# Conditioned transformer block: gated linear attention and a top-one expert layer

A Trainium2 kernel in raw Bass, and a series of changes to it. Each change is traced through the code, then its result is given.

The kernel walks `NBLK` blocks of `T * P` rows, and `run_steps` overlaps three phases: one step projects block i, attends block `i - PER` and routes block `i - PER - 1`. SP loads inputs and weights, the Tensor engine fills the PSUM banks, and the Scalar and Vector engines normalise, split values into high and low parts, and choose an expert for each row. Pool computes powers and low parts, and scatters each block's `rows` into `dispatched` at `slot_no`. Then `run_experts` takes the `E` experts through pairs of buffers indexed by `y`, and Pool scatters `res[y]` into `out` at `token_at[y]`. Semaphores carry the order between engines and between dependent instructions of one engine; most compute counts begin at `START` and are awaited through `n()`, while each DMA adds 16.

## The inputs

The reference program's inputs, by name, type and shape:

~~~text
L0_attn_x: float32 [4, 2048, 256]
L0_attn_Wq: float32 [256, 256]
L0_attn_Wk: float32 [256, 256]
L0_attn_Wv: float32 [256, 256]
L0_attn_Wu: float32 [256, 256]
L0_attn_Wo: float32 [256, 256]
L0_ffn_Wg: float32 [256, 16]
L0_ffn_w1: float32 [16, 256, 1024]
L0_ffn_w2: float32 [16, 1024, 256]
L0_c: float32 [4, 256]
L0_wmod: float32 [256, 1536]
~~~

## The kernel

This version passes the check below. Parts that the changes do not touch are left out, as marked.

~~~python
from contextlib import ExitStack
import concourse.bass as bass
from concourse import mybir
ALU = mybir.AluOpType
ACT = mybir.ActivationFunctionType
AX = mybir.AxisListType
F32 = mybir.dt.float32
F32R = mybir.dt.float32r
BF16 = mybir.dt.bfloat16
U32 = mybir.dt.uint32
P = 128
START = 2
def n(count):
    return count + START
def adaln_block_kernel(nc, x, w_kvuq, w_o, w_gate, w_experts, c_t, w_mod, out):
    NBLK, _, XW = x.shape
    D = w_o.shape[2]
    H = D // P
    T = XW // D
    BLK = T * P
    NB = c_t.shape[2]
    PER = NBLK // NB
    E = w_gate.shape[2]
    EW = w_experts.shape[2]
    F = EW // (2 * H)
    NF = F // P
    CAP = (NBLK * BLK + E - 1) // E
    HEAD = 16
    NH = D // HEAD
    ROW = 2 * D + 8
    GATE0, TOKEN = 2 * D, 2 * D + NB
    FAR = 65536.0
    LN_EPS, RMS_FLOOR = 1e-5, 1e-12
    assert CAP == BLK and H == 2 and T == 4 and PER == 4 and D % HEAD == 0
    dispatched = nc.dram_tensor("dispatched_dram", [E * CAP, ROW], F32, kind="Internal").ap()
    slots = dispatched.rearrange("(e p t) w -> e p (t w)", p=P, t=T)
    out_blocks = out.rearrange("(i p t) d -> i p (t d)", p=P, t=T)
    with ExitStack() as ctx:
        def sem(name):
            return ctx.enter_context(nc.semaphore(name))
        bank = [ctx.enter_context(nc.psum_tensor(f"bank{i}", [P, 512], F32)) for i in range(8)]
        X = bank[0:2]
        KV = bank[2:4]
        UB, KVSUM = bank[4], bank[5]
        O = bank[6:8]
        Y = [[UB, KVSUM], O]
        def sb(name, shape, dt=F32, stack=ctx):
            return stack.enter_context(nc.sbuf_tensor(name, shape, dt))
# ... lines 49 to 54 left out
        def asb(name, shape, dt=F32):
            return sb(name, shape, dt, attention)
# ... lines 57 to 75 left out
        GA, SB, CB = range(3)
# ... lines 77 to 177 left out
        stats2_done, mv2_done, var2_done, xc_done, h2_done = (
            sem(s) for s in ("stats2_done", "mv2_done", "var2_done", "xc_done", "h2_done"))
        route_step, shifted_done, chosen_done, slot_step, slots_done = (
            sem(s) for s in ("route_step", "shifted_done", "chosen_done", "slot_step", "slots_done"))
        e_lo_done, f_lo_done, w_lo_done, factor_step, scaled_done, token_done = (
            sem(s) for s in ("e_lo_done", "f_lo_done", "w_lo_done", "factor_step", "scaled_done", "token_done"))
        stats1_seen, stats2_seen, scatter_turn = (
            sem(s) for s in ("stats1_seen", "stats2_seen", "scatter_turn"))
        rstd1_done, h_lo_done, q_lo_done, rstd2_done, res_done = (
            sem(s) for s in ("rstd1_done", "h_lo_done", "q_lo_done", "rstd2_done", "res_done"))
        block = ctx.enter_context(nc.Block())
        def run_steps(eng, step, batch_end, last):
            step(0, 0, 0, p1=True, p2=False, p3=False, ahead=True)
            with eng.Fori(1, PER) as r:
                step(r, 0, r, p1=True, p2=False, p3=False, ahead=True)
            batch_end(0)
            step(PER, 1, 0, p1=True, p2=True, p3=False, ahead=True)
            with eng.Fori(1, NB - 1) as b:
                with eng.Fori(1, PER) as r:
                    step(b * PER + r, b, r, p1=True, p2=True, p3=True, ahead=True)
                batch_end(b)
                step(b * PER + PER, b + 1, 0, p1=True, p2=True, p3=True, ahead=True)
            with eng.Fori(1, PER - 1) as r:
                step(r + (NB - 1) * PER, NB - 1, r, p1=True, p2=True, p3=True, ahead=True)
            step(NBLK - 1, NB - 1, PER - 1, p1=True, p2=True, p3=True, ahead=False)
            batch_end(NB - 1)
            with eng.Fori(0, PER) as r:
                step(r + NBLK, NB, r, p1=False, p2=True, p3=True, ahead=False)
            last(NBLK - 1)
        def run_experts(eng, body, last):
            body(0, 0, 0, False, True)
            body(1, 0, 1, True, True)
            with eng.Fori(1, E // 2 - 1) as pair:
                body(2 * pair, pair, 0, True, True)
                body(2 * pair + 1, pair, 1, True, True)
            body(E - 2, E // 2 - 1, 0, True, True)
            body(E - 1, E // 2 - 1, 1, True, False)
            last(E - 1, E // 2 - 1, 1)
        def start_counts(eng, *sems):
            for s in sems:
                eng.sem_inc(s, START)
        @block.sync
        def _(sp):
            sp.dma_start(xa[:, :, :], x[0]).then_inc(x_in, 16)
            sp.dma_start(q_ring[:, 0:2, :, :], w_kvuq).then_inc(weights_in, 16)
            sp.dma_start(w_raw[:, 0:H * 6 * D], w_mod).then_inc(weights_in, 16)
            sp.dma_start(wo[:, :, :], w_o).then_inc(weights_in, 16)
            sp.wait_ge(rows_zero, 1)
            def zero_slots(s):
                for e in range(PER):
                    sp.dma_start(slots[s * PER + e], rows[:, :, :]).then_inc(zeros_out, 16)
            def load_x(i):
                sp.wait_ge(xn_done, n(i))
                sp.dma_start(xa[:, :, :], x[i]).then_inc(x_in, 16)
            def swap_x1(j, more):
                sp.wait_ge(x1_done, n(2 * j + 2))
                sp.dma_start(out_blocks[j], x1[:, :, :]).then_inc(x1_out, 16)
                if more:
                    sp.dma_start(xr[:, :, :], x[j + 1]).then_inc(xr_in, 16)
            with sp.Fori(0, PER) as s:
                load_x(s + 1)
                zero_slots(s)
            sp.dma_start(xr[:, :, :], x[0]).then_inc(xr_in, 16)
            with sp.Fori(PER, NBLK - 1) as s:
                load_x(s + 1)
                swap_x1(s - PER, True)
            sp.wait_ge(mod_done, n(2 * NB))
            sp.dma_start(w_raw[:, :], w_experts[0]).then_inc(w_in, 16)
            with sp.Fori(NBLK - 1 - PER, NBLK - 1) as j:
                swap_x1(j, True)
            swap_x1(NBLK - 1, False)
            sp.wait_ge(x1_out, 16 * NBLK)
            sp.wait_ge(rows_out, 16 * (NBLK * T + 1))
            sp.dma_start(got[0][:, :, :], slots[0]).then_inc(got_in[0], 16)
            sp.dma_start(got[1][:, :, :], slots[1]).then_inc(got_in[1], 16)
            def load_w(e):
                sp.wait_ge(w_hi_out, n(4 * e))
                sp.wait_ge(w_lo_done, n(4 * e))
                sp.dma_start(w_raw[:, :], w_experts[e]).then_inc(w_in, 16)
            def load_rows(e, y):
                sp.wait_ge(res_done, n(e - 1))
                sp.dma_start(got[y][:, :, :], slots[e]).then_inc(got_in[y], 16)
            load_w(1)
            with sp.Fori(1, E // 2) as pair:
                load_w(2 * pair)
                load_rows(2 * pair, 0)
                load_w(2 * pair + 1)
                load_rows(2 * pair + 1, 1)
            sp.wait_ge(res_out, 16 * (E * T + 1))
        @block.gpsimd
        def _(pool):
            start_counts(pool, rstd1_done, h_lo_done, q_lo_done, rstd2_done, res_done)
            pool.dma_start(c_raw[:, :, :], c_t).then_inc(res_out, 16)
            pool.dma_start(wg[:, :, :], w_gate).then_inc(rows_out, 16)
            nc.gpsimd.memset(rows[:, :, :], 0.0).then_inc(rows_zero, 1)
            nc.gpsimd.memset(ident[:, :], 0.0).then_inc(tri_made, 1)
            nc.gpsimd.memset(tri[:, :], 1.0).then_inc(tri_made, 1)
            nc.gpsimd.memset(head_mask[:, :], 1.0 / HEAD).then_inc(tri_made, 1)
            nc.gpsimd.memset(row_onehot[:, :, :], 0.0).then_inc(tri_made, 1)
            pool.wait_ge(tri_made, 4)
            nc.gpsimd.affine_select(out=ident[:, :], in_=ident[:, :], compare_op=ALU.not_equal, fill=1.0,
                                    base=0, pattern=[[-1, P]], channel_multiplier=1).then_inc(consts_pool, 1)
            per_half = [[-HEAD, P // HEAD], [0, HEAD]]
            nc.gpsimd.affine_select(out=head_mask[:, :], in_=head_mask[:, :], compare_op=ALU.is_ge, fill=0.0,
                                    base=0, pattern=per_half, channel_multiplier=1).then_inc(tri_made, 1)
            pool.wait_ge(tri_made, 5)
            nc.gpsimd.affine_select(out=head_mask[:, :], in_=head_mask[:, :], compare_op=ALU.is_ge, fill=0.0,
                                    base=HEAD - 1, pattern=[[HEAD, P // HEAD], [0, HEAD]],
# ... lines 286 to 289 left out
            nc.gpsimd.iota(rank[:, :], pattern=[[-1, E]], base=E, channel_multiplier=0,
                           allow_small_or_imprecise_dtypes=True).then_inc(consts_pool, 1)
            nc.gpsimd.iota(token_no[:, :], pattern=[[1, T]], base=-int(FAR), channel_multiplier=T,
                           allow_small_or_imprecise_dtypes=True).then_inc(consts_pool, 1)
            nc.gpsimd.affine_select(out=before[:, :], in_=tri[:, :], compare_op=ALU.is_gt, fill=0.0,
# ... lines 295 to 297 left out
            def rstd_first(i):
                pool.wait_ge(var1_done, n(i + 1))
                nc.gpsimd.tensor_tensor(rstd1[:, :], var1[:, :], exponent[:, :], ALU.pow).then_inc(rstd1_done, 1)
            def low_part(i):
                for c in range(H):
                    pool.wait_ge(h_hi_done, n(2 * i + c + 1))
                    nc.gpsimd.tensor_tensor(h_lo[:, c, :], h32[:, c, :], h_hi[:, c, :],
                                            ALU.subtract).then_inc(h_lo_done, 1)
            pool.wait_ge(consts_dve, 1)
            rstd_first(0)
            low_part(0)
            def step(i, b, r, p1, p2, p3, ahead):
                j, k = i - PER, i - PER - 1
                if p2:
                    for c in range(H):
                        pool.wait_ge(q_hi_done, n(2 * j + c + 1))
                        nc.gpsimd.tensor_tensor(q_lo[:, c, :], q_ring[:, r, c, :], q_hi[:, c, :],
                                                ALU.subtract).then_inc(q_lo_done, 1)
                if p3:
                    rstd_second(k)
                if ahead:
                    rstd_first(i + 1)
                    low_part(i + 1)
                if p3:
                    scatter_rows(k)
            def rstd_second(k):
                pool.wait_ge(var2_done, n(k + 1))
                nc.gpsimd.tensor_tensor(rstd2[:, :], var2[:, :], exponent[:, :], ALU.pow).then_inc(rstd2_done, 1)
            def scatter_rows(k):
                pool.wait_ge(slots_done, n(k + 1))
                pool.wait_ge(x1_copied, n(k + 1))
                pool.wait_ge(zeros_out, 16 * E)
                pool.wait_ge(rows_out, 16 * (T * k + 1))
                pool.sem_inc(scatter_turn, 1)
                for t in range(T):
                    nc.gpsimd.indirect_dma_start(
                        dispatched, bass.IndirectOffsetOnAxis(ap=slot_no[:, t:t + 1], axis=0),
                        rows[:, t, :], None, bounds_check=E * CAP - 1, oob_is_err=False).then_inc(rows_out, 16)
            def last(k):
                rstd_second(k)
                scatter_rows(k)
            run_steps(pool, step, lambda b: None, last)
            def finish(e, pair, y):
                pool.wait_ge(scaled_done, n(e + 1))
                pool.wait_ge(got_in[y], 16 * (pair + 1))
                nc.gpsimd.tensor_tensor(res[y][:, :, :], res[y][:, :, :], got[y][:, :, D:2 * D],
                                        ALU.add).then_inc(res_done, 1)
                pool.wait_ge(token_done, n(e + 1))
                pool.wait_ge(res_done, n(e + 1))
                pool.wait_ge(x1_out, 16 * NBLK)
                pool.wait_ge(res_out, 16 * (T * e + 1))
                pool.sem_inc(scatter_turn, 1)
                for t in range(T):
                    nc.gpsimd.indirect_dma_start(
                        out, bass.IndirectOffsetOnAxis(ap=token_at[y][:, t:t + 1], axis=0),
                        res[y][:, t, :], None, bounds_check=NBLK * BLK - 1, oob_is_err=False).then_inc(res_out, 16)
            def body(e, pair, y, prev, nxt):
                if prev:
                    finish(e - 1, pair if y else pair - 1, 1 - y)
            run_experts(pool, body, finish)
        @block.scalar
        def _(act):
            start_counts(act, h_scaled, kv_hi_out, u_out, q_out, sq_out, rms_out, gt_hi_out, x1_copied,
                         h2t_out, prob_out, e_hi_out, f_hi_out, w_hi_out, factor0_out)
            act.wait_ge(weights_in, 16 * 3)
            act.wait_ge(res_out, 16)
            nc.scalar.activation(c_silu[:, :, :], c_raw[:, :, :], ACT.Silu).then_inc(c_ready, 1)
            for c in range(H):
                nc.scalar.activation(w4_hi[:, c, :], q_ring[:, c, :, :].rearrange("p h w -> p (h w)"),
                                     ACT.Copy).then_inc(w4_hi_done, 1)
            def scale_h(i):
                for c in range(H):
                    act.wait_ge(h_turned, n(2 * i + c + 1))
                    act.wait_ge(h_lo_done, n(2 * i))
                    act.wait_ge(mod_t_read, 2)
                    nc.scalar.activation(h32[:, c, :], X[c][:, :], ACT.Identity, bias=shift1[:, c, bass.ds(i, 1)],
                                         scale=scale1[:, c, bass.ds(i, 1)]).then_inc(h_scaled, 1)
            def kv_high(i, t):
                act.wait_ge(kv_done, n(4 * i + t + 1))
                act.wait_ge(kv_summed, n(4 * i + t - 1))
                nc.scalar.activation(k_hi[t % 2][:, :], KV[t % 2][:, 0:D], ACT.Relu)
                nc.scalar.activation(v2[t % 2][:, :, 0:P], KV[t % 2][:, D:2 * D].rearrange("p (c w) -> p c w", c=H),
                                     ACT.Copy).then_inc(kv_hi_out, 1)
            def silu_u(i, r, pr):
                act.wait_ge(u_done, n(2 * i + pr + 1))
                nc.scalar.activation(u_ring[:, r, 2 * pr:2 * pr + 2, :].rearrange("p t d -> p (t d)"),
                                     UB[:, :], ACT.Silu).then_inc(u_out, 1)
            def copy_x1(k):
                act.wait_ge(x1_done, n(2 * k + 2))
                act.wait_ge(rows_out, 16 * (T * k + 1))
                act.wait_ge(zeros_out, 16 * E)
                nc.scalar.activation(rows[:, :, D:2 * D], x1[:, :, :], ACT.Copy).then_inc(x1_copied, 1)
            def keep_h2t(k):
                for c in range(H):
                    act.wait_ge(h2_turned, n(2 * k + c + 1))
                    act.wait_ge(logits_done, n(k))
                    nc.scalar.activation(h2t[:, c, :], X[c][:, :], ACT.Copy).then_inc(h2t_out, 1)
            def exp_logits(k):
                act.wait_ge(shifted_done, n(k + 1))
                act.wait_ge(slots_done, n(k))
                nc.scalar.activation(prob[:, :, :], below_top[:, :, :], ACT.Exp).then_inc(prob_out, 1)
# ... lines 399 to 442 left out
            def last(k):
                copy_x1(k)
                keep_h2t(k)
                exp_logits(k)
            run_steps(act, step, lambda b: None, last)
            def split_w(e, y, piece):
                act.wait_ge(w_in, 16 * (e + 1))
                act.wait_ge(y_part, n(NF * (e - 1)))
                part = slice(piece * EW // 4, (piece + 1) * EW // 4)
                nc.scalar.activation(w_hi[y][:, part], w_raw[:, part], ACT.Copy).then_inc(w_hi_out, 1)
            def rows_high(e, y):
                for c in range(H):
                    act.wait_ge(e_turned, n(2 * e + c + 1))
                    act.wait_ge(hid_done, n(NF * (e - 1)))
                    nc.scalar.activation(e_hi[y][:, c, :], X[c][:, :], ACT.Copy).then_inc(e_hi_out, 1)
# ... lines 458 to 483 left out
        def _(dve):
            start_counts(dve, stats1_done, mv1_done, var1_done, xn_done, h_hi_done, kv_lo_done, q_hi_done,
# ... lines 486 to 488 left out
                         e_lo_done, f_lo_done, w_lo_done, factor_step, scaled_done, token_done, mod_read)
            nc.vector.memset(exponent[:, :], -0.5).then_inc(consts_dve, 1)
            nc.vector.memset(ones[:, :], 1.0).then_inc(consts_dve, 1)
            nc.vector.memset(seen[:, :], 0.0).then_inc(consts_dve, 1)
            def norm_stats_first(i):
                dve.wait_ge(x_in, 16 * (i + 1))
                for t in range(T):
                    ins = nc.vector.bn_stats(stats1[:, t, :], xa[:, t, :])
                ins.then_inc(stats1_done, 1)
                dve.wait_ge(stats1_done, n(i + 1))
                dve.sem_inc(stats1_seen, 1)
                for t in range(T):
                    ins = nc.vector.bn_aggr(mv1[:, t, :], stats1[:, t, :])
                ins.then_inc(mv1_done, 1)
                dve.wait_ge(mv1_done, n(i + 1))
                nc.vector.tensor_scalar(var1[:, :], mv1[:, :, 1], LN_EPS, None, ALU.add).then_inc(var1_done, 1)
            def normalise_first(i):
                dve.wait_ge(rstd1_done, n(i + 1))
                dve.wait_ge(h_turned, n(2 * i))
                for t in range(T):
                    ins = nc.vector.tensor_scalar(xn[:, t, :], xa[:, t, :], mv1[:, t, 0:1], rstd1[:, t:t + 1],
                                                  ALU.subtract, ALU.mult)
                ins.then_inc(xn_done, 1)
            def h_high(i):
                for c in range(H):
                    dve.wait_ge(h_scaled, n(2 * i + c + 1))
                    dve.wait_ge(q_done, n(2 * i))
                    nc.vector.tensor_copy(h_hi[:, c, :], h32[:, c, :]).then_inc(h_hi_done, 1)
# ... lines 517 to 529 left out
            nc.vector.tensor_scalar(scale1[:, :, :].rearrange("p c (b r) -> p c b r", r=PER),
                                    by_row[:, 1, :, :].unsqueeze(3).to_broadcast([P, H, NB, PER]),
                                    1.0, None, ALU.add).then_inc(mod_t_read, 1)
            h_high(0)
            def kv_low(i, t):
                dve.wait_ge(kv_hi_out, n(4 * i + t + 1))
                nc.vector.scalar_tensor_tensor(out=k_lo[t % 2][:, :], in0=KV[t % 2][:, 0:D], scalar=0.0,
                                               in1=k_hi[t % 2][:, :], op0=ALU.max, op1=ALU.subtract)
                nc.vector.tensor_tensor(v2[t % 2][:, :, P:2 * P],
                                        KV[t % 2][:, D:2 * D].rearrange("p (c w) -> p c w", c=H),
                                        v2[t % 2][:, :, 0:P], ALU.subtract).then_inc(kv_lo_done, 1)
            def batch_end(b):
# ... lines 542 to 548 left out
                dve.wait_ge(att_kv_step, n(3 * b + 1))
                nc.vector.tensor_tensor(kv_a[:, :, :], kv_a[:, :, :], kv_b[:, :, :], ALU.add).then_inc(att_kv_step, 1)
                dve.wait_ge(att_kv_step, n(3 * b + 2))
                nc.vector.tensor_copy(kv_hi[:, :, :], kv_a[:, :, :]).then_inc(att_kv_step, 1)
# ... lines 553 to 564 left out
            def make_mods():
                guards = 0
                for b in range(NB):
                    for half in range(2):
                        dve.wait_ge(mod_done, n(2 * b + half + 1))
                        g_psum, s_psum = (O[half][:, 0:D], O[half][:, D:2 * D]) if half == 0 else (
                            O[half][:, D:2 * D], O[half][:, 0:D])
                        g_out = gb_all[:, b, :] if half else mods[:, b, GA, :]
                        if guards:
                            dve.wait_ge(g_guard, guards)
                        nc.vector.tensor_scalar(g_size, g_psum, 0.25, None, ALU.max)
                        nc.vector.tensor_scalar(g_sign, g_psum, 0.0, 2.0, ALU.is_ge,
                                                ALU.mult).then_inc(g_guard, 1)
                        nc.vector.tensor_scalar(mods[:, b, CB if half else SB, :], s_psum,
                                                1.0 if half else 0.0, None, ALU.add).then_inc(mod_read, 1)
                        dve.wait_ge(g_guard, guards + 1)
                        nc.vector.scalar_tensor_tensor(out=g_size, in0=g_psum, scalar=-1.0, in1=g_size,
                                                       op0=ALU.mult, op1=ALU.max).then_inc(g_guard, 1)
                        dve.wait_ge(g_guard, guards + 2)
                        nc.vector.scalar_tensor_tensor(out=g_out, in0=g_sign, scalar=-1.0, in1=g_size,
                                                       op0=ALU.add, op1=ALU.mult).then_inc(g_guard, 1)
                        guards += 3
            def norm_stats_second(k):
                dve.wait_ge(x1_done, n(2 * k + 2))
                for t in range(T):
                    ins = nc.vector.bn_stats(stats2[:, t, :], x1[:, t, :])
                ins.then_inc(stats2_done, 1)
                dve.wait_ge(stats2_done, n(k + 1))
                dve.sem_inc(stats2_seen, 1)
                for t in range(T):
                    ins = nc.vector.bn_aggr(mv2[:, t, :], stats2[:, t, :])
                ins.then_inc(mv2_done, 1)
                dve.wait_ge(mv2_done, n(k + 1))
                nc.vector.tensor_scalar(var2[:, :], mv2[:, :, 1], LN_EPS, None, ALU.add).then_inc(var2_done, 1)
                for t in range(T):
                    ins = nc.vector.scalar_tensor_tensor(out=xc[:, t, :], in0=x1[:, t, :], scalar=mv2[:, t, 0:1],
                                                         in1=mods[:, row_of(k), CB, :], op0=ALU.subtract, op1=ALU.mult)
                ins.then_inc(xc_done, 1)
            def row_of(k):
                return k // PER
            def modulate(k):
                dve.wait_ge(rstd2_done, n(k + 1))
                dve.wait_ge(xc_done, n(k + 1))
                dve.wait_ge(rows_out, 16 * (T * k + 1))
                dve.wait_ge(zeros_out, 16 * E)
                for t in range(T):
                    ins = nc.vector.scalar_tensor_tensor(out=rows[:, t, 0:D], in0=xc[:, t, :], scalar=rstd2[:, t:t + 1],
                                                         in1=mods[:, row_of(k), SB, :], op0=ALU.mult, op1=ALU.add)
                ins.then_inc(h2_done, 1)
            ROUTE = 10
            def wide(ap):
                return ap.unsqueeze(2).to_broadcast([P, T, E])
            def shift_logits(k):
                dve.wait_ge(logits_done, n(k + 1))
                logits = O[0][:, 0:T * E].rearrange("p (t e) -> p t e", t=T)
                nc.vector.tensor_reduce(top[:, :], logits, AX.X, ALU.max).then_inc(route_step, 1)
                dve.wait_ge(route_step, n(ROUTE * k + 1))
                nc.vector.tensor_tensor(below_top[:, :, :], logits, wide(top[:, :]), ALU.subtract).then_inc(shifted_done, 1)
            def choose(k):
                dve.wait_ge(prob_out, n(k + 1))
                nc.vector.tensor_reduce(ptop[:, :], prob[:, :, :], AX.X, ALU.max).then_inc(route_step, 1)
                nc.vector.tensor_reduce(psum_[:, :], prob[:, :, :], AX.X, ALU.add).then_inc(route_step, 1)
                dve.wait_ge(route_step, n(ROUTE * k + 2))
                nc.vector.tensor_tensor(is_top[:, :, :], prob[:, :, :], wide(ptop[:, :]),
                                        ALU.is_equal).then_inc(route_step, 1)
                dve.wait_ge(route_step, n(ROUTE * k + 4))
                nc.vector.tensor_tensor(ranked[:, :, :], is_top[:, :, :],
                                        rank[:, :].unsqueeze(1).to_broadcast([P, T, E]), ALU.mult).then_inc(route_step, 1)
                dve.wait_ge(route_step, n(ROUTE * k + 5))
                nc.vector.tensor_reduce(best[:, :], ranked[:, :, :], AX.X, ALU.max).then_inc(route_step, 1)
                nc.vector.reciprocal(rsum[:, :], psum_[:, :])
                dve.wait_ge(route_step, n(ROUTE * k + 6))
                nc.vector.tensor_tensor(chosen[:, :, :], ranked[:, :, :], wide(best[:, :]),
                                        ALU.is_equal).then_inc(chosen_done, 1)
                dve.wait_ge(chosen_done, n(k + 1))
                nc.vector.tensor_tensor(gate[:, :], ptop[:, :], rsum[:, :], ALU.mult).then_inc(route_step, 1)
                nc.vector.tensor_copy(rows[:, :, TOKEN], token_no[:, :])
                dve.wait_ge(route_step, n(ROUTE * k + 7))
                nc.vector.tensor_tensor(rows[:, :, GATE0:GATE0 + NB],
                                        row_onehot[:, row_of(k), :].unsqueeze(1).to_broadcast([P, T, NB]),
                                        gate[:, :].unsqueeze(2).to_broadcast([P, T, NB]), ALU.mult)
                nc.vector.tensor_scalar(first_slot[:, :], best[:, :], -float(CAP), float(E * CAP), ALU.mult, ALU.add)
                nc.vector.tensor_reduce(newly[:, :], chosen[:, :, :].rearrange("p t e -> p e t"),
                                        AX.X, ALU.add).then_inc(route_step, 1)
                nc.vector.tensor_scalar(token_no[:, :], token_no[:, :], float(BLK), None, ALU.add)
            def number_slots(k):
                dve.wait_ge(places_done, n(k + 1))
                places = O[1][:, 0:T * E].rearrange("p (t e) -> p t e", t=T)
                nc.vector.tensor_tensor(picked[:, :, :], places, chosen[:, :, :], ALU.mult).then_inc(route_step, 1)
                dve.wait_ge(route_step, n(ROUTE * k + 8))
                nc.vector.tensor_tensor(seen[:, :], seen[:, :], newly[:, :], ALU.add)
                dve.wait_ge(route_step, n(ROUTE * k + 9))
                nc.vector.tensor_reduce(place[:, :], picked[:, :, :], AX.X, ALU.add).then_inc(route_step, 1)
                dve.wait_ge(route_step, n(ROUTE * k + 10))
                nc.vector.tensor_scalar(over[:, :], place[:, :], float(CAP), FAR, ALU.is_ge, ALU.mult)
                nc.vector.tensor_tensor(slot[:, :], place[:, :], first_slot[:, :], ALU.add).then_inc(slot_step, 1)
                dve.wait_ge(slot_step, n(k + 1))
                nc.vector.tensor_tensor(slot_no[:, :], slot[:, :], over[:, :], ALU.add).then_inc(slots_done, 1)
            def step(i, b, r, p1, p2, p3, ahead):
                j, k = i - PER, i - PER - 1
                if p2:
                    for c in range(H):
                        dve.wait_ge(att_done, n(2 * j))
                        dve.wait_ge(q_out, n(2 * j + c + 1))
                        nc.vector.tensor_copy(q_hi[:, c, :], q_ring[:, r, c, :]).then_inc(q_hi_done, 1)
                if p1:
# ... lines 671 to 675 left out
                if p2:
# ... lines 677 to 684 left out
                    nc.vector.tensor_reduce(ssq[:, :], sq[:, :, :].rearrange("p t (h w) -> p (t h) w", w=HEAD),
                                            AX.X, ALU.add).then_inc(ssq_sum, 1)
                    dve.wait_ge(ssq_sum, n(j + 1))
                    nc.vector.tensor_scalar(ssq[:, :], ssq[:, :], HEAD * RMS_FLOOR ** 2, None,
                                            ALU.max).then_inc(ssq_done, 1)
                if p3:
                    modulate(k)
# ... lines 692 to 719 left out
                if p2:
                    for pr in range(2):
                        dve.wait_ge(wo_done, n(2 * j + pr + 1))
                        dve.wait_ge(xr_in, 16 * (j + 1))
                        if p3:
                            dve.wait_ge(x1_out, 16 * j)
                            dve.wait_ge(x1_copied, n(j))
                            dve.wait_ge(xc_done, n(j))
                        nc.vector.tensor_tensor(x1[:, 2 * pr:2 * pr + 2, :].rearrange("p t d -> p (t d)"), O[pr][:, :],
                                                xr[:, 2 * pr:2 * pr + 2, :].rearrange("p t d -> p (t d)"),
                                                ALU.add).then_inc(x1_done, 1)
            def batch_end_all(b):
                if isinstance(b, int) and b == 0:
                    make_mods()
                batch_end(b)
            def last(k):
                norm_stats_second(k)
                modulate(k)
                shift_logits(k)
                choose(k)
                number_slots(k)
            run_steps(dve, step, batch_end_all, last)
            def split_w(e, y, piece):
                dve.wait_ge(w_hi_out, n(4 * e + piece + 1))
                part = slice(piece * EW // 4, (piece + 1) * EW // 4)
                nc.vector.tensor_tensor(w_lo[y][:, part], w_raw[:, part], w_hi[y][:, part],
                                        ALU.subtract).then_inc(w_lo_done, 1)
            def rows_low(e, y):
                for c in range(H):
                    dve.wait_ge(e_hi_out, n(2 * e + c + 1))
                    nc.vector.tensor_tensor(e_lo[y][:, c, :], X[c][:, :], e_hi[y][:, c, :],
                                            ALU.subtract).then_inc(e_lo_done, 1)
            def results_landed(e):
                if not (isinstance(e, int) and e < 2):
                    dve.wait_ge(res_out, 16 * (T * (e - 1) + 1))
            def scale_y(e, y):
                dve.wait_ge(y_part, n(NF * (e + 1)))
                dve.wait_ge(factor_step, n((NB - 1) * (e + 1)))
                results_landed(e)
                for pr in range(2):
                    ins = nc.vector.tensor_tensor(res[y][:, 2 * pr:2 * pr + 2, :].rearrange("p t d -> p (t d)"),
                                                  Y[y][pr][:, :],
                                                  factor[:, 2 * pr:2 * pr + 2, :].rearrange("p t d -> p (t d)"), ALU.mult)
                ins.then_inc(scaled_done, 1)
            for piece in range(4):
                split_w(0, 0, piece)
            rows_low(0, 0)
            def body(e, pair, y, prev, nxt):
                for f in range(NF):
                    dve.wait_ge(f_hi_out, n(NF * e + f + 1))
                    nc.vector.scalar_tensor_tensor(out=f_lo[f % 2][:, :], in0=KV[f % 2][:, :], scalar=0.0,
                                                   in1=f_hi[f % 2][:, :], op0=ALU.max,
                                                   op1=ALU.subtract).then_inc(f_lo_done, 1)
                    if nxt and f % 2 == 1:
                        split_w(e + 1, 1 - y, f // 2)
                    if prev and f == 0:
                        scale_y(e - 1, 1 - y)
                    if f == 2:
                        dve.wait_ge(got_in[y], 16 * (pair + 1))
                        results_landed(e)
                        nc.vector.tensor_scalar(token_at[y][:, :], got[y][:, :, TOKEN], FAR, None,
                                                ALU.add).then_inc(token_done, 1)
                    if 3 <= f < 3 + NB - 1:
                        row = f - 2
                        dve.wait_ge(factor0_out, n(e + 1))
                        dve.wait_ge(factor_step, n((NB - 1) * e + row - 1))
                        for t in range(T):
                            ins = nc.vector.scalar_tensor_tensor(
                                out=factor[:, t, :], in0=gb_all[:, row, :],
                                scalar=got[y][:, t, GATE0 + row:GATE0 + row + 1],
                                in1=factor[:, t, :], op0=ALU.mult, op1=ALU.add)
                        ins.then_inc(factor_step, 1)
                    if nxt and f == NF - 1:
                        rows_low(e + 1, 1 - y)
            run_experts(dve, body, lambda e, pair, y: scale_y(e, y))
        @block.tensor
        def _(pe):
            start_counts(pe, h_turned, kv_done, u_done, q_done, kv_summed, att_done, g_turned, wo_done,
                         h2_turned, logits_done, places_done, e_turned, hid_done, y_part, mod_done)
            def tile(t):
                return slice(t * P, (t + 1) * P)
            def turn(src, done):
                for c in range(H):
                    for t in range(T):
                        ins = nc.tensor.transpose(X[c][:, tile(t)], src[:, t, c * P:(c + 1) * P], ident[:, :])
                    ins.then_inc(done, 1)
# ... lines 806 to 814 left out
            def turn_xn(i, j):
                pe.wait_ge(xn_done, n(i + 1))
                if j is None:
                    pe.wait_ge(h_scaled, n(2 * i))
                else:
                    pe.wait_ge(gt_lo_done, n(2 * j + 2))
                turn(xn, h_turned)
# ... lines 822 to 848 left out
            def sum_kv(i, b, r, t):
                pe.wait_ge(kv_lo_done, n(4 * i + t + 1))
                opens = isinstance(r, int) and r == 0 and t == 0
                if opens:
                    pe.wait_ge(att_kv, n(b))
                ends = False
                for c in range(H):
                    nc.tensor.matmul(KVSUM[:, c * 2 * P:(c + 1) * 2 * P], k_hi[t % 2][:, c * P:(c + 1) * P],
                                     v2[t % 2][:, c, :], start=opens and c == 0, stop=ends, skip_group_check=True)
                    ins = nc.tensor.matmul(KVSUM[:, c * 2 * P:c * 2 * P + P], k_lo[t % 2][:, c * P:(c + 1) * P],
                                           v2[t % 2][:, c, 0:P], start=False, stop=ends, skip_group_check=True)
                ins.then_inc(kv_summed, 1)
            def project_q(i):
                for c in range(H):
                    pe.wait_ge(kv_lo_done, n(4 * i + 3 + c))
                    out_ch = slice(3 * D + c * P, 3 * D + (c + 1) * P)
                    m = 0
                    for a, w in ((h_hi, w4_hi), (h_hi, w4_lo), (h_lo, w4_hi)):
                        for kk in range(H):
                            ins = nc.tensor.matmul(KV[c][:, :], w[:, kk, out_ch], a[:, kk, :],
                                                   start=(m == 0), stop=(m == 3 * H - 1))
                            m += 1
                    ins.then_inc(q_done, 1)
            def attend(j, bj):
                pe.wait_ge(att_kv, n(bj + 1))
                pe.wait_ge(q_lo_done, n(2 * j + 2))
                for pr in range(2):
                    pe.wait_ge(x1_done, n(2 * j - 1 + pr))
                    for t in (2 * pr, 2 * pr + 1):
                        for c in range(H):
                            dst = O[pr][:, (t % 2) * D + c * P:(t % 2) * D + (c + 1) * P]
                            nc.tensor.matmul(dst, q_hi[:, c, tile(t)], kv_hi[:, c, :], start=True, stop=False)
                            nc.tensor.matmul(dst, q_hi[:, c, tile(t)], kv_lo[:, c, :], start=False, stop=False)
                            ins = nc.tensor.matmul(dst, q_lo[:, c, tile(t)], kv_hi[:, c, :], start=False, stop=True)
                    ins.then_inc(att_done, 1)
            def project_out(j, bj, k):
                pe.wait_ge(wog_done, n(bj + 1))
                pe.wait_ge(gt_lo_done, n(2 * j + 2))
                for pr in range(2):
                    if k is not None:
                        pe.wait_ge(slots_done if pr else shifted_done, n(k + 1))
                    for t in (2 * pr, 2 * pr + 1):
                        m = 0
# ... lines 892 to 897 left out
            def turn_h2(k, i):
                pe.wait_ge(h2_done, n(k + 1))
                if i is not None:
                    pe.wait_ge(h_scaled, n(2 * i + 2))
                turn(rows, h2_turned)
            def logits(k, j):
                pe.wait_ge(rows_out, 16)
                pe.wait_ge(h2t_out, n(2 * k + 2))
                if j is not None:
                    pe.wait_ge(gated, n(2 * j + 1))
                for t in range(T):
                    for c in range(H):
                        ins = nc.tensor.matmul(O[0][:, t * E:(t + 1) * E], h2t[:, c, tile(t)], wg[:, c, :],
                                               start=(c == 0), stop=(c == H - 1))
                ins.then_inc(logits_done, 1)
# ... lines 913 to 960 left out
            def batch_end(b):
                if isinstance(b, int) and b == 0:
                    spread_mods()
# ... lines 964 to 977 left out
            def last(k):
                turn_h2(k, None)
                logits(k, None)
                count_places(k)
            run_steps(pe, step, batch_end, last)
            def turn_rows(e, pair, y):
                pe.wait_ge(got_in[y], 16 * (pair + 1))
                pe.wait_ge(e_lo_done, n(2 * e))
                turn(got[y], e_turned)
            def hidden(e, y, f):
                pe.wait_ge(f_lo_done, n(NF * e + f - 1))
                m = 0
                for w, a in ((w_hi, e_hi), (w_lo, e_hi), (w_hi, e_lo)):
                    w1 = w[y][:, 0:H * F].rearrange("p (c f) -> p c f", c=H)
                    for c in range(H):
                        ins = nc.tensor.matmul(KV[f % 2][:, :], w1[:, c, f * P:(f + 1) * P], a[y][:, c, :],
                                               start=(m == 0), stop=(m == 3 * H - 1))
                        m += 1
                ins.then_inc(hid_done, 1)
            def partial_y(e, y, f):
                pe.wait_ge(f_lo_done, n(NF * e + f + 1))
                for t in range(T):
                    dst = Y[y][t // 2][:, (t % 2) * D:(t % 2 + 1) * D]
                    m = 0
                    for a, w in ((f_hi, w_hi), (f_hi, w_lo), (f_lo, w_hi)):
                        w2 = w[y][:, H * F:2 * H * F].rearrange("p (f d) -> p f d", f=NF)
                        ins = nc.tensor.matmul(dst, a[f % 2][:, tile(t)], w2[:, f, :],
                                               start=(f == 0 and m == 0 and t % 2 == 0),
                                               stop=(f == NF - 1 and m == 2), skip_group_check=True)
                        m += 1
                ins.then_inc(y_part, 1)
# ... lines 1009 to 1022 left out
def kernel(L0_attn_x, L0_attn_Wq, L0_attn_Wk, L0_attn_Wv, L0_attn_Wu, L0_attn_Wo, L0_ffn_Wg, L0_ffn_w1,
# ... lines 1024 to 1027 left out
    def halves(w):
        w = np.asarray(w)
        return np.ascontiguousarray(w.reshape(-1, P, w.shape[1]).transpose(1, 0, 2))
# ... lines 1031 to 1046 left out
    args = [nc.dram_tensor(name, a.shape, mybir.dt.from_np(a.dtype), kind="ExternalInput").ap()
            for name, a in arrays.items()]
    out = nc.dram_tensor("out_dram", (b * l, d), F32, kind="ExternalOutput").ap()
# ... lines 1050 to 1053 left out
~~~

## The check

Each version is built for the chip and then run in the instruction-level simulator with its race detector on. The run must end, and the outputs must be finite and agree with the reference within bounds. A version can fail by a data race (a PSUM bank conflict among them), a semaphore race, a deadlock, NaN or inf, wrong values, a read of memory that it has not written, or a refusal by the build. The simulator fills memory that was never written with NaN and refuses most reads of bytes that still belong to an earlier tile.

## Change 1, to the kernel above

~~~diff
--- before.py
+++ after.py
@@ -324,11 +324,10 @@
                 pool.wait_ge(var2_done, n(k + 1))
                 nc.gpsimd.tensor_tensor(rstd2[:, :], var2[:, :], exponent[:, :], ALU.pow).then_inc(rstd2_done, 1)
             def scatter_rows(k):
+                pool.wait_ge(zeros_out, 16 * E)
                 pool.wait_ge(slots_done, n(k + 1))
                 pool.wait_ge(x1_copied, n(k + 1))
-                pool.wait_ge(zeros_out, 16 * E)
                 pool.wait_ge(rows_out, 16 * (T * k + 1))
-                pool.sem_inc(scatter_turn, 1)
                 for t in range(T):
                     nc.gpsimd.indirect_dma_start(
                         dispatched, bass.IndirectOffsetOnAxis(ap=slot_no[:, t:t + 1], axis=0),
@@ -342,11 +341,10 @@
                 pool.wait_ge(got_in[y], 16 * (pair + 1))
                 nc.gpsimd.tensor_tensor(res[y][:, :, :], res[y][:, :, :], got[y][:, :, D:2 * D],
                                         ALU.add).then_inc(res_done, 1)
+                pool.wait_ge(x1_out, 16 * NBLK)
                 pool.wait_ge(token_done, n(e + 1))
                 pool.wait_ge(res_done, n(e + 1))
-                pool.wait_ge(x1_out, 16 * NBLK)
                 pool.wait_ge(res_out, 16 * (T * e + 1))
-                pool.sem_inc(scatter_turn, 1)
                 for t in range(T):
                     nc.gpsimd.indirect_dma_start(
                         out, bass.IndirectOffsetOnAxis(ap=token_at[y][:, t:t + 1], axis=0),
~~~

The change reorders the waits in `scatter_rows` and `finish` and removes the `sem_inc` on `scatter_turn` from both. Two things are to be checked: whether every wait in `scatter_rows` and `finish` still holds back the first `indirect_dma_start` behind it with no `sem_inc` between them, and whether no engine depends on the count of `scatter_turn`.

In `scatter_rows` Pool executes four waits before `for t in range(T):`: `zeros_out` at `16 * E`, `slots_done` and `x1_copied` at `n(k + 1)`, and `rows_out` at `16 * (T * k + 1)`. Pool issues nothing between them and the counts only rise, so passing all four means the same in any order. A semaphore wait happens on the issuing sequencer before a DMA is dispatched, so the scatters stay behind all four. In `finish`, `x1_out` moves ahead of `token_done`. SP loads `got[y]` only after its own `sp.wait_ge(x1_out, 16 * NBLK)`, and Pool has already waited for `got_in[y]`, so the moved wait is met on arrival.

In the printed code `scatter_turn` stands at its allocation and on the two removed lines, and no wait names it. It rose before the four scatters were issued, so that rise did not state that one of these four had finished. What follows a scatter counts completion: `copy_x1` and `modulate` wait for `rows_out`, SP reads `slots` after `rows_out` at `16 * (NBLK * T + 1)`, and `results_landed` waits for `res_out`. Those orders stand.

Verdict: it passes the check.

Result: the version passed the check.

## Change 2, to the kernel above

~~~diff
--- before.py
+++ after.py
@@ -749,13 +749,10 @@
                     dve.wait_ge(e_hi_out, n(2 * e + c + 1))
                     nc.vector.tensor_tensor(e_lo[y][:, c, :], X[c][:, :], e_hi[y][:, c, :],
                                             ALU.subtract).then_inc(e_lo_done, 1)
-            def results_landed(e):
-                if not (isinstance(e, int) and e < 2):
-                    dve.wait_ge(res_out, 16 * (T * (e - 1) + 1))
             def scale_y(e, y):
                 dve.wait_ge(y_part, n(NF * (e + 1)))
                 dve.wait_ge(factor_step, n((NB - 1) * (e + 1)))
-                results_landed(e)
+                dve.wait_ge(res_out, 16 * (T * (e - 1) + 1) if not isinstance(e, int) else max(16, 16 * (T * (e - 1) + 1)))
                 for pr in range(2):
                     ins = nc.vector.tensor_tensor(res[y][:, 2 * pr:2 * pr + 2, :].rearrange("p t d -> p (t d)"),
                                                   Y[y][pr][:, :],
@@ -776,7 +773,6 @@
                         scale_y(e - 1, 1 - y)
                     if f == 2:
                         dve.wait_ge(got_in[y], 16 * (pair + 1))
-                        results_landed(e)
                         nc.vector.tensor_scalar(token_at[y][:, :], got[y][:, :, TOKEN], FAR, None,
                                                 ALU.add).then_inc(token_done, 1)
                     if 3 <= f < 3 + NB - 1:
~~~

The change removes `results_landed`, writes its `res_out` wait directly into `scale_y` with a floor of 16, and drops the call before `token_at` is written. Two things are to be checked: whether the scatter that last used `token_at[y]` has finished before it is overwritten at `f == 2`, and whether the `scale_y` wait protects `res[y]` for integer and register values of `e`.

Pool's `finish` for expert 0 scatters `res[0]` with offsets from `token_at[0]`, four DMAs that take `res_out` from 16 to 80. The next write of `token_at[0]` is the Vector engine's at `f == 2` of `body` for e = 2. Ahead of it, at `f == 0`, `scale_y` for expert 1 waits for 16 * (4 * 0 + 1) = 16, the count left by the load of `c_raw`. Then `got_in[0]` is awaited at 32. SP issues that load in `load_rows` once `res_done` reaches `n(1)`, which the add in `finish` raises before its scatters are issued. Expert 2's rows can therefore land while a scatter of expert 0 still reads `token_at[0]`, and the offsets are overwritten under it.

In `scale_y`, `res[y]` was last read by the scatters of expert e - 2, which end at `16 * (T * (e - 1) + 1)`. A register `e` waits for exactly that; integers 0 and 1 follow no such scatter and wait for 16; larger integers keep the formula. `res[y]` is protected, but `token_at[0]` needed 80 and is written after a wait for 16.

Verdict: it fails with a data race.

Result: the version failed with a data race.

~~~text
RaceCondition: Single-core race (core 0)
WRITE(token_at0) without proper synchronization with prior op READ(token_at0) that updates res_out to 32, but this WRITE only waited on res_out >= 16.
Prior Instruction I-628 :  PL DMACopy out=[dt.float32@out_dram_set:[[256, 8192], [1, 256]]] in=[dt.float32@res0_set:[[1024, 128], [1, 256]], dt.uint32@token_at0_set:[[4, 128], [1, 1]], R[Pool_val_8191_626]] queue=qPoolDynamic mode=Copy oob_is_err=False cce_op=AluOpType.bypass single_packet=False ant_dge_precooked=False  update:S[res_out]+=16
[cut]
~~~

## Change 3, on top of change 1

~~~diff
--- before.py
+++ after.py
@@ -216,12 +216,16 @@
         def start_counts(eng, *sems):
             for s in sems:
                 eng.sem_inc(s, START)
+        def in_register(eng, value):
+            return value if isinstance(value, int) else eng.snap(value)
         @block.sync
         def _(sp):
             sp.dma_start(xa[:, :, :], x[0]).then_inc(x_in, 16)
             sp.dma_start(q_ring[:, 0:2, :, :], w_kvuq).then_inc(weights_in, 16)
+            sp.dma_start(c_raw[:, :, :], c_t).then_inc(weights_in, 16)
             sp.dma_start(w_raw[:, 0:H * 6 * D], w_mod).then_inc(weights_in, 16)
             sp.dma_start(wo[:, :, :], w_o).then_inc(weights_in, 16)
+            sp.dma_start(wg[:, :, :], w_gate).then_inc(weights_in, 16)
             sp.wait_ge(rows_zero, 1)
             def zero_slots(s):
                 for e in range(PER):
@@ -324,10 +328,11 @@
                 pool.wait_ge(var2_done, n(k + 1))
                 nc.gpsimd.tensor_tensor(rstd2[:, :], var2[:, :], exponent[:, :], ALU.pow).then_inc(rstd2_done, 1)
             def scatter_rows(k):
-                pool.wait_ge(zeros_out, 16 * E)
                 pool.wait_ge(slots_done, n(k + 1))
                 pool.wait_ge(x1_copied, n(k + 1))
+                pool.wait_ge(zeros_out, 16 * E)
                 pool.wait_ge(rows_out, 16 * (T * k + 1))
+                pool.sem_inc(scatter_turn, 1)
                 for t in range(T):
                     nc.gpsimd.indirect_dma_start(
                         dispatched, bass.IndirectOffsetOnAxis(ap=slot_no[:, t:t + 1], axis=0),
@@ -341,10 +346,11 @@
                 pool.wait_ge(got_in[y], 16 * (pair + 1))
                 nc.gpsimd.tensor_tensor(res[y][:, :, :], res[y][:, :, :], got[y][:, :, D:2 * D],
                                         ALU.add).then_inc(res_done, 1)
-                pool.wait_ge(x1_out, 16 * NBLK)
                 pool.wait_ge(token_done, n(e + 1))
                 pool.wait_ge(res_done, n(e + 1))
-                pool.wait_ge(res_out, 16 * (T * e + 1))
+                landed = in_register(pool, 16 * (T * e + 1))
+                pool.wait_ge(x1_out, 16 * NBLK)
+                pool.wait_ge(res_out, landed)
                 for t in range(T):
                     nc.gpsimd.indirect_dma_start(
                         out, bass.IndirectOffsetOnAxis(ap=token_at[y][:, t:t + 1], axis=0),
@@ -357,8 +363,7 @@
         def _(act):
             start_counts(act, h_scaled, kv_hi_out, u_out, q_out, sq_out, rms_out, gt_hi_out, x1_copied,
                          h2t_out, prob_out, e_hi_out, f_hi_out, w_hi_out, factor0_out)
-            act.wait_ge(weights_in, 16 * 3)
-            act.wait_ge(res_out, 16)
+            act.wait_ge(weights_in, 16 * 5)
             nc.scalar.activation(c_silu[:, :, :], c_raw[:, :, :], ACT.Silu).then_inc(c_ready, 1)
             for c in range(H):
                 nc.scalar.activation(w4_hi[:, c, :], q_ring[:, c, :, :].rearrange("p h w -> p (h w)"),
@@ -587,8 +592,9 @@
                 for t in range(T):
                     ins = nc.vector.bn_stats(stats2[:, t, :], x1[:, t, :])
                 ins.then_inc(stats2_done, 1)
-                dve.wait_ge(stats2_done, n(k + 1))
-                dve.sem_inc(stats2_seen, 1)
+                all_stats = in_register(dve, n(k + 1))
+                dve.wait_ge(consts_dve, 1)
+                dve.wait_ge(stats2_done, all_stats)
                 for t in range(T):
                     ins = nc.vector.bn_aggr(mv2[:, t, :], stats2[:, t, :])
                 ins.then_inc(mv2_done, 1)
@@ -609,7 +615,7 @@
                     ins = nc.vector.scalar_tensor_tensor(out=rows[:, t, 0:D], in0=xc[:, t, :], scalar=rstd2[:, t:t + 1],
                                                          in1=mods[:, row_of(k), SB, :], op0=ALU.mult, op1=ALU.add)
                 ins.then_inc(h2_done, 1)
-            ROUTE = 10
+            ROUTE = 9
             def wide(ap):
                 return ap.unsqueeze(2).to_broadcast([P, T, E])
             def shift_logits(k):
~~~

The change adds SP loads of `c_raw` and `wg` on `weights_in`, rearranges waits, takes some counts through `in_register`, and sets `ROUTE` to 9. Two things are to be checked: whether every DMA that writes `c_raw` or `wg` has landed before the readers of that buffer start, and whether `route_step` rises by exactly `ROUTE` in each block.

The version it starts from loads `c_raw` on Pool with `pool.dma_start(c_raw[:, :, :], c_t).then_inc(res_out, 16)`, and the diff leaves that line in place. SP now issues its own load of `c_raw` as its third DMA, ahead of its first wait, `sp.wait_ge(rows_zero, 1)`. Pool issues its load after `start_counts`, also without a wait. The Trainium skill, "DMA: Bandwidth & Descriptors", gives the completion semaphore as the ordering between DMAs, so the two writes are unordered. The `Silu` waits for all five SP loads on `weights_in` but no longer for `res_out`, so Pool's write can overlap the read too. `wg` is doubled likewise, behind `c_raw` on each queue. Both copies of `c_raw` carry the same values, but the check refuses the overlap all the same.

`route_step` rises ten times per block: once in `shift_logits`, seven times in `choose`, twice in `number_slots`. With `ROUTE = 9`, block 1 first waits for `n(10)`, which block 0 already supplied. That second fault needs a second block; the unordered writes of `c_raw` stand at the kernel's head.

Verdict: it fails with a data race.

Result: the version failed with a data race.

~~~text
RaceCondition: Single-core race (core 0)
WRITE(c_raw) without proper synchronization with prior op WRITE(c_raw) that updates res_out to 16, but this WRITE only waited on res_out >= 0. Both are SDMA packets (numbered per (queue, engine) ring, over the whole run, in the order their producers registered them): prior is packets on SWDGE queue 0 (qPoolDynamic) engines 0,1,2,3,4,5,6,7,8,9,10,11,12,13,14,15 (#0 on engine 0); current is packets on HWDGE queue of SP (qSPDynamicHW) engines 0,1,2,3,4,5,6,7,8,9,10,11,12,13,14,15 (#2 on engine 0): different DMA queues, and nothing but a waited semaphore orders packets across queues. Remedy: wait  [cut]
[cut]
~~~

## Change 4, to the kernel above

~~~diff
--- before.py
+++ after.py
@@ -611,7 +611,7 @@
                     ins = nc.vector.scalar_tensor_tensor(out=rows[:, t, 0:D], in0=xc[:, t, :], scalar=rstd2[:, t:t + 1],
                                                          in1=mods[:, row_of(k), SB, :], op0=ALU.mult, op1=ALU.add)
                 ins.then_inc(h2_done, 1)
-            ROUTE = 10
+            ROUTE = 9
             def wide(ap):
                 return ap.unsqueeze(2).to_broadcast([P, T, E])
             def shift_logits(k):
~~~

The change sets `ROUTE`, the stride per block in the `route_step` wait counts, to 9 instead of 10. Two things are to be checked: whether `shift_logits`, `choose` and `number_slots` together raise `route_step` by exactly `ROUTE` per block, and whether the wait before `below_top` is written can be met only after the same block's `top` is complete.

`shift_logits` raises `route_step` once, for `top`. `choose` raises it seven times, for `ptop`, `psum_`, `is_top`, `ranked`, `best`, `gate` and `newly`. `number_slots` adds two, for `picked` and `place`. A block adds ten while the stride is nine, so the awaited counts fall one further behind with each block.

Before block 1 the count stands at `n(10)`. `shift_logits(1)` reduces the logits into `top`, whose completion brings `n(11)`, and then executes `dve.wait_ge(route_step, n(ROUTE * k + 1))`, which is now `n(10)`. Block 0 has met that already, so the wait passes while the reduction is unfinished, and the next Vector instruction reads `wide(top[:, :])` for `below_top`. The Trainium skill, "VectorE: DVE Perf Modes", states that the drain between two Vector instructions does not make such a read safe, and that a fresh statistic was read stale.

Block 0 multiplies the stride by zero and is ordered. The wait in `shift_logits` is the first `route_step` wait of block 1, so the unordered read of `top` comes before every other short wait.

Verdict: it fails with a data race.

Result: the version failed with a data race.

~~~text
RaceCondition: Single-core race (core 0)
READ(top) without proper synchronization with prior op WRITE(top) which is DVE instruction #318, but this READ is only synchronized with DVE instructions through #311.
Prior Instruction I-2456 : DVE TensorReduce wait:S[logits_done]>=R[DVE_tmp_2342] out=[dt.float32@top_set:[[4, 128], [1, 4]]] in=[dt.float32@bank6_set:[[512, 128], [16, 4], [1, 16]]] op=AluOpType.max axis=AxisListType.X  update:S[route_step]++1
Current Instruction I-2462 : DVE TensorTensor wait:S[route_step]>=R[DVE_tmp_2459] out=[dt.float32@below_top_set:[[64, 128], [1, 64]]] in=[dt.float32@bank6_set:[[512, 128], [1, 64]], dt.float32@top_set:[[4, 128], [1, 4], [0, 16]]] op=AluOpType.subtract  update:S[shifted_done]++1
~~~

## Change 5, to the kernel above

~~~diff
--- before.py
+++ after.py
@@ -651,11 +651,10 @@
                 dve.wait_ge(places_done, n(k + 1))
                 places = O[1][:, 0:T * E].rearrange("p (t e) -> p t e", t=T)
                 nc.vector.tensor_tensor(picked[:, :, :], places, chosen[:, :, :], ALU.mult).then_inc(route_step, 1)
+                nc.vector.tensor_tensor(seen[:, :], seen[:, :], newly[:, :], ALU.add)
                 dve.wait_ge(route_step, n(ROUTE * k + 8))
-                nc.vector.tensor_tensor(seen[:, :], seen[:, :], newly[:, :], ALU.add)
+                nc.vector.tensor_reduce(place[:, :], picked[:, :, :], AX.X, ALU.add).then_inc(route_step, 1)
                 dve.wait_ge(route_step, n(ROUTE * k + 9))
-                nc.vector.tensor_reduce(place[:, :], picked[:, :, :], AX.X, ALU.add).then_inc(route_step, 1)
-                dve.wait_ge(route_step, n(ROUTE * k + 10))
                 nc.vector.tensor_scalar(over[:, :], place[:, :], float(CAP), FAR, ALU.is_ge, ALU.mult)
                 nc.vector.tensor_tensor(slot[:, :], place[:, :], first_slot[:, :], ALU.add).then_inc(slot_step, 1)
                 dve.wait_ge(slot_step, n(k + 1))
~~~

The change moves the `seen` update in `number_slots` ahead of the first `route_step` wait, lowers the count awaited before each later step by one, and drops a wait. Two things are to be checked: whether the remaining waits guarantee `picked` before `place` is reduced and `place` before `over` and `slot` are computed, and whether `newly` is complete when `seen` is updated.

Within a block `newly` brings `route_step` to `n(ROUTE * k + 8)`, `picked` to `n(ROUTE * k + 9)` and `place` to `n(ROUTE * k + 10)`. The reduction into `place` reads `picked`, but now stands behind the wait for 8, which `newly` meets. `over` and `slot` read `place` behind the wait for 9, which `picked` meets. Neither wait guarantees its operand.

`newly` is reduced near the end of `choose`, and the update of `seen` reads it. That update now stands ahead of the wait for 8. The last `route_step` count awaited before it is 7, raised by `gate`, and `places_done` is the Tensor engine's count, which no printed line ties to `newly`. The read of `newly` is therefore unordered, and it comes ahead of `place` and `over` in the Vector engine's program, so it is met first.

One intervening Vector instruction removed the measured stale reads on trn2, and the `token_no` update and `picked` stand between `newly` and `seen`. By that measurement this read may come out right on the chip, though the check refuses it, whereas `over` directly follows `place` and can read it stale.

Verdict: it fails with a data race.

Result: the version failed with a data race.

~~~text
RaceCondition: Single-core race (core 0)
READ(newly) without proper synchronization with prior op WRITE(newly) which is DVE instruction #260, but this READ is only synchronized with DVE instructions through #256.
Prior Instruction I-2501 : DVE TensorReduce out=[dt.float32@newly_set:[[16, 128], [1, 16]]] in=[dt.bfloat16@chosen_set:[[64, 128], [1, 16], [16, 4]]] op=AluOpType.add axis=AxisListType.X  update:S[route_step]++1
Current Instruction I-2515 : DVE TensorTensor out=[dt.bfloat16@seen_set:[[16, 128], [1, 16]]] in=[dt.bfloat16@seen_set:[[16, 128], [1, 16]], dt.float32@newly_set:[[16, 128], [1, 16]]] op=AluOpType.add 
~~~
